# A change to a kernel

A Trainium2 kernel in raw Bass. Each change is traced through the code before it is run; then its result is given, and at the end why.

## The inputs

From the reference program:

~~~python
kernel_name = 'mk_adaln_d1_jaxref_r4_66eb12'
_drawn_inputs = setup_inputs
def setup_inputs(seed: int=0):
    np.random.seed(seed)
    _w = jnp.asarray
    def _L0_attn_setup():
        import jax, jax.numpy as jnp
        import numpy as np
        D_MODEL = 256
        N_HEADS = 16
        TOP_FACTOR = 5
        key = jax.random.key(seed)
        ks = jax.random.split(key, 9)
        B, L, D = (2, 1024, D_MODEL)
        s = 0.02
        return {'x': jax.random.normal(ks[0], (B, L, D), dtype=jnp.float32), 'Wq': jax.random.normal(ks[1], (D, D), dtype=jnp.float32) * s, 'bq': jnp.zeros((D,), dtype=jnp.float32), 'Wk': jax.random.normal(ks[2], (D, D), dtype=jnp.float32) * s, 'bk': jnp.zeros((D,), dtype=jnp.float32), 'Wv': jax.random.normal(ks[3], (D, D), dtype=jnp.float32) * s, 'bv': jnp.zeros((D,), dtype=jnp.float32), 'Wo': jax.random.normal(ks[4], (D, D), dtype=jnp.float32) * s, 'bo': jnp.zeros((D,), dtype=jnp.float32)}
    _L0_attn_in = _L0_attn_setup()
    def _L0_ffn_setup():
        import jax, jax.numpy as jnp
        import numpy as np
        H, F, E, TOPK = (256, 1024, 8, 2)
        B, S = (4, 256)
        key = jax.random.key(seed)
        ks = jax.random.split(key, 7)
        s_h = 1.0 / np.sqrt(H)
        s_f = 1.0 / np.sqrt(F)
        return {'x': jax.random.normal(ks[0], (B, S, H), dtype=jnp.float32), 'router_w': jax.random.uniform(ks[1], (H, E), jnp.float32, -s_h, s_h), 'router_b': jax.random.uniform(ks[2], (E,), jnp.float32, -s_h, s_h), 'w1': jax.random.uniform(ks[3], (E, H, F), jnp.float32, -s_h, s_h), 'b1': jax.random.uniform(ks[4], (E, F), jnp.float32, -s_h, s_h), 'w2': jax.random.uniform(ks[5], (E, F, H), jnp.float32, -s_f, s_f), 'b2': jax.random.uniform(ks[6], (E, H), jnp.float32, -s_f, s_f)}
    _L0_ffn_in = _L0_ffn_setup()
    _L0_c = _w((lambda *s: np.random.randn(*s).astype(np.float32) * 0.05)(2, 256))
    _L0_wmod = _w((lambda *s: np.random.randn(*s).astype(np.float32) * 0.05)(256, 6 * 256) * 256 ** (-0.5))
    _d = {'L0_attn_x': _L0_attn_in['x'], 'L0_attn_Wq': _L0_attn_in['Wq'], 'L0_attn_bq': _L0_attn_in['bq'], 'L0_attn_Wk': _L0_attn_in['Wk'], 'L0_attn_bk': _L0_attn_in['bk'], 'L0_attn_Wv': _L0_attn_in['Wv'], 'L0_attn_bv': _L0_attn_in['bv'], 'L0_attn_Wo': _L0_attn_in['Wo'], 'L0_attn_bo': _L0_attn_in['bo'], 'L0_ffn_router_w': _L0_ffn_in['router_w'], 'L0_ffn_router_b': _L0_ffn_in['router_b'], 'L0_ffn_w1': _L0_ffn_in['w1'], 'L0_ffn_b1': _L0_ffn_in['b1'], 'L0_ffn_w2': _L0_ffn_in['w2'], 'L0_ffn_b2': _L0_ffn_in['b2'], 'L0_c': _L0_c, 'L0_wmod': _L0_wmod}
    _x0 = _d['L0_attn_x']
    _d['L0_attn_x'] = jax.random.normal(jax.random.fold_in(jax.random.key(seed), 1), (2, 2048, 256), dtype=_x0.dtype)
    del _x0
    return _d
def setup_inputs(seed=0):
    import zlib
    import numpy as np
    out = dict(_drawn_inputs(seed))
    spreads = {'L0_attn_bq': (0.0, 0.8),
     'L0_attn_bk': (0.0, 2.0),
     'L0_attn_bv': (0.0, 0.8),
     'L0_attn_bo': (0.0, 0.321)}
    factors = {'L0_attn_Wq': 8.0,
     'L0_attn_Wk': 8.0,
     'L0_attn_Wv': 8.0,
     'L0_attn_Wo': 8.0,
     'L0_ffn_router_b': 6.604,
     'L0_ffn_b1': 26.458,
     'L0_ffn_b2': 8.0}
    for name, (base, spread) in spreads.items():
        noise = np.random.default_rng([zlib.crc32(name.encode()), seed]).standard_normal(out[name].shape)
        drawn = base * np.exp(spread * noise) if base else spread * noise
        out[name] = jnp.asarray(drawn.astype(out[name].dtype))
    for name, factor in factors.items():
        out[name] = (out[name] * factor).astype(out[name].dtype)
    return out
~~~

## The kernel

This version passes the check below. Parts that the changes do not touch are left out, as marked.

~~~python
from contextlib import ExitStack
import concourse.bass as bass
from concourse import mybir
F32 = mybir.dt.float32
BF16 = mybir.dt.bfloat16
F16 = mybir.dt.float16
I32 = mybir.dt.int32
U32 = mybir.dt.uint32
ALU = mybir.AluOpType
ACT = mybir.ActivationFunctionType
AX = mybir.AxisListType.X
P = 128
B, L, D = 2, 2048, 256
H = 16
HD = D // H
N = B * H
TPB = L // P
NT = B * TPB
# ... lines 19 to 21 left out
QT = -(-TOP // P)
# ... lines 23 to 25 left out
SEG = 4
# ... lines 27 to 30 left out
KR = TERMS * HD
E, F, TOPK = 8, 1024, 2
FB = F // P
# ... lines 34 to 40 stand in the diff
        return
    eng.wait_ge(sem, value)
def places(nc, own, block):
    sems = []
    def clear():
        nc.clear_and_free_semaphores(sems)
        nc.all_engine_barrier()
    def sem(name):
        sems.append(nc.alloc_semaphore(f"{block}_{name}"))
        return sems[-1]
# ... lines 51 to 54 left out
def pipeline(eng, stages, trips=NT):
    lag = len(stages) - 1
    def step(q, c):
        for s, stage in enumerate(stages):
            t = 4 * q + c - s
            if stage is None or isinstance(t, int) and not 0 <= t < trips:
                continue
            stage(t, (c - s) % 4)
# ... lines 63 to 73 left out
class Chain:
    def __init__(self, eng, sem, base=0):
        self.eng, self.sem, self.base, self.n = eng, sem, base, 0
    def __call__(self, ins):
        ins.then_inc(self.sem, 1)
        self.n += 1
        self.eng.wait_ge(self.sem, self.base + self.n)
def setup_block(nc, ctx, io, cst):
    with ExitStack() as own:
        sb, ps, sem = places(nc, own, "setup")
# ... lines 84 to 96 left out
        c_here, w_here, wq_here, x_here = sem("c_here"), sem("w_here"), sem("wq_here"), [sem(f"x_here{i}") for i in range(8)]
# ... lines 98 to 103 left out
        with nc.Block() as block:
            @block.sync
            def _(sp):
                with nc.allow_non_contiguous_dma(reason="512 elements of the conditioning vector"):
                    for k in range(KD):
                        sp.dma_start(c_in[:, k * B:(k + 1) * B], io["c"][:, k * P:(k + 1) * P].rearrange("b p -> p b")).then_inc(c_here, 16)
                for i in range(8):
                    sp.dma_start(x[:, 4 * i:4 * i + 4, :], xv[:, 4 * i:4 * i + 4, :]).then_inc(x_here[i], 16)
                sp.wait_ge(mod_done, 12)
                sp.dma_start(io["mod_d"], mod[:, :, :]).then_inc(mod_saved, 16)
                sp.wait_ge(mod_saved, 16)
            @block.scalar
            def _(act):
# ... lines 117 to 131 left out
            def _(pool):
                pool.memset(cst["zero"][:, :], 0.0)
                step = Chain(pool, g_step)
                pool.memset(cst["eps"][:, :], EPS).then_inc(const_done, 1)
                step(pool.memset(cst["ident"][:, :], 0.0))
                pool.affine_select(out=cst["ident"][:, :], in_=cst["ident"][:, :], compare_op=ALU.not_equal, fill=1.0,
                                   base=0, pattern=[[-1, P]], channel_multiplier=1).then_inc(const_done, 1)
                step(pool.memset(cst["identb"][:, :], 0.0))
                pool.affine_select(out=cst["identb"][:, :], in_=cst["identb"][:, :], compare_op=ALU.not_equal, fill=1.0,
                                   base=0, pattern=[[-1, P]], channel_multiplier=1).then_inc(const_done, 1)
            @block.tensor
            def _(pe):
# ... lines 144 to 160 left out
            def _(dve):
# ... lines 162 to 192 left out
def project_block(nc, ctx, io, cst):
    with ExitStack() as own:
        sb, ps, sem = places(nc, own, "project")
        R = 4
# ... lines 197 to 205 left out
        x_here = [sem(f"x_here{i}") for i in range(R)]
        v_step, xh_done, h_done, h_ps, ht_done = sem("v_step"), sem("xh_done"), sem("h_done"), sem("h_ps"), sem("ht_done")
        qkv_ps, y_done, v_done, part0_done, sq_done = sem("qkv_ps"), sem("y_done"), sem("v_done"), sem("part0_done"), sem("sq_done")
        rest_done, part1_done, part2_done, norm_done, cleared = sem("rest_done"), sem("part1_done"), sem("part2_done"), sem("norm_done"), sem("cleared")
# ... lines 210 to 218 left out
        with nc.Block() as block:
            @block.sync
            def _(sp):
                def load(t, c):
                    wait(sp, h_done, t - R + 1)
                    sp.dma_start(x[c][:, :], row_of(xv[bass.ds(t, 1)].rearrange("a p d -> p a d"), D)).then_inc(x_here[c], 16)
                def clear(t, c):
                    sp.dma_start(row_of(attn[bass.ds(t, 1)].rearrange("a p d -> p a d"), W), cst["zero"][:, 0:W]).then_inc(cleared, 16)
                pipeline(sp, [load, None, None, clear])
                sp.wait_ge(cleared, 16 * NT)
# ... lines 229 to 279 left out
            def _(pe):
# ... lines 281 to 295 left out
def select_block(nc, ctx, io, cst):
    with ExitStack() as own:
        sb, ps, sem = places(nc, own, "select")
# ... lines 299 to 312 left out
        same = sb("same", [P, P], F16)
        before = sb("before", [P, P], F16)
        p_n = ps("p_n", [P, SEGL], F32)
        p_c = ps("p_c", [P, 512], F32)
        p_t = [ps(f"p_t{i}", [P, P], F32) for i in range(SEG)]
# ... lines 318 to 322 left out
        with nc.Block() as block:
            @block.gpsimd
            def _(pool):
                step = Chain(pool, g_step)
                step(pool.memset(same[:, :], 0.0))
                for s in range(-SEG + 1, SEG):
                    step(pool.affine_select(out=same[:, :], in_=same[:, :], compare_op=ALU.not_equal, fill=1.0,
                                            base=s * N, pattern=[[-1, P]], channel_multiplier=1))
                step(pool.memset(before[:, :], 0.0))
                for s in range(1, SEG):
                    step(pool.affine_select(out=before[:, :], in_=before[:, :], compare_op=ALU.not_equal, fill=1.0,
                                            base=s * N, pattern=[[-1, P]], channel_multiplier=1))
                pool.iota(cst["slots"][:, :], [[1, TOPE]], base=0, channel_multiplier=0, allow_small_or_imprecise_dtypes=True).then_inc(const_done, 1)
            @block.tensor
            def _(pe):
# ... lines 338 to 356 left out
            def _(dve):
# ... lines 358 to 367 left out
                base = step.n
# ... lines 369 to 387 left out
                dve.scalar_tensor_tensor(out=gt[:, :], in0=nv[:, :], scalar=0.0, in1=gt[:, :], op0=ALU.add, op1=ALU.add, accum_out=cnt[:, 0:1]).then_inc(cnt_done, 1)
# ... lines 389 to 392 left out
                dve.tensor_scalar(hit[:, :], nv[:, :], -1.0, None, ALU.add).then_inc(pos_done, 1)
                dve.wait_ge(pos_ps, 1)
                pos = cst["pos"].rearrange("p (s j) n -> p s j n", s=SEG)
                for j in range(per_seg):
                    dve.tensor_copy(pos[:, :, j, :], p_t[j][:, :].rearrange("p (s n) -> p s n", s=SEG)).then_inc(v_step, 1)
                    step.n += 1
                dve.wait_ge(v_step, step.n)
def attend_block(nc, ctx, io, cst):
    with ExitStack() as own:
        sb, ps, sem = places(nc, own, "attend")
# ... lines 403 to 428 left out
        idx = [sb(f"idx{i}", [P, QT], U32) for i in range(2)]
# ... lines 430 to 438 left out
        vh_done, hot_done = sem("vh_done"), sem("hot_done")
        k_here, q_here = [sem(f"k_here{i}") for i in range(U)], [sem(f"q_here{i}") for i in range(U)]
        k_ps, k_done, gather_ps, q_done, ids_done = sem("k_ps"), sem("k_done"), sem("gather_ps"), sem("q_done"), sem("ids_done")
        a_ps, a_done, mpart_done, mrow_ps, mrow_done = sem("a_ps"), sem("a_done"), sem("mpart_done"), sem("mrow_ps"), sem("mrow_done")
# ... lines 443 to 450 stand in the diff
        def parts(n, i, s):
            return qk[:, i, bass.ds(n, 1), s, :, :].rearrange("p a r d -> p (a r d)")
        def qspan(c):
            return c * P, QTAIL if c == QT - 1 else P
        def steps(eng, run):
            for c in range(U):
                run(c, c)
            with eng.Fori(1, N // U - 1) as i:
                for c in range(U):
                    run(U * i + c, c)
            for c in range(U):
                run(N - U + c, c)
        def has(n):
            return not isinstance(n, int) or 0 <= n < N
        with nc.Block() as block:
            @block.sync
            def _(sp):
                def stack(n, u):
                    sp.wait_ge(k_done, KQ * (n + 1))
                    for at, r in STACK_K:
                        sp.dma_start(kt[u][at * HD:(at + 1) * HD, :], kt[u][r * HD:(r + 1) * HD, :]).then_inc(k_here[u], 16)
                    sp.wait_ge(q_done, n + 1)
                    for at, r, count in STACK_Q:
                        sp.dma_start(qt[u][at * HD:(at + count) * HD, :], qg[u][r * HD:(r + count) * HD, :]).then_inc(q_here[u], 16)
                steps(sp, stack)
            @block.gpsimd
            def _(pool):
# ... lines 478 to 487 left out
                for g in range(GRP):
                    step(pool.affine_select(out=fold[:, :], in_=fold[:, :], compare_op=ALU.not_equal, fill=1.0,
                                            base=-32 * g, pattern=[[-1, HD + 1]], channel_multiplier=1))
                step(pool.memset(idw[:, :], float(H)))
                pool.affine_select(out=idw[:, :], in_=idw[:, :], compare_op=ALU.not_equal, fill=float(P * H),
                                   base=-(KR + 1), pattern=[[0, 1]], channel_multiplier=1).then_inc(const_done, 1)
                def spread_v(n, u):
# ... lines 495 to 503 stand in the diff
                    for c in range(QT):
                        q0, q = qspan(c)
                        pool.indirect_dma_start(out=io["attn_d"], out_offset=bass.IndirectOffsetOnAxis(ap=idx[u % 2][0:q, c:c + 1], axis=0),
                                                in_=outs[u % 2][0:q, c, :], in_offset=None).then_inc(scattered[u % 2], 16)
# ... lines 508 to 510 left out
                def run(n, u):
                    if has(n + 3):
# ... lines 513 to 522 stand in the diff
            def _(dve):
                def one_hot(n, i0, i1):
                    if i0 == 0:
                        wait(dve, gather_ps, n)
                    for i in range(i0, i1):
                        dve.tensor_scalar(hot[:, i, :], cst["slots"][:, :], cst["pos"][:, i, bass.ds(n, 1)], None, ALU.is_equal).then_inc(hot_done, 1)
                def maximum(n, u, j):
                    c, k = divmod(j, L // CH)
                    dve.wait_ge(a_ps, NCH * n + j + 1)
                    if c < QT - 1:
                        dve.tensor_reduce(mxh[:, c, k:k + 1], p_a[(u + j) % 2][:, :], AX, ALU.max).then_inc(a_done, 1)
                    else:
                        dve.tensor_reduce(mxh[:, c, 0:1], p_a[(u + j) % 2][:, 0:KPIECE], AX, ALU.max).then_inc(a_done, 1)
                def minus_maximum(n):
                    dve.wait_ge(a_done, NCH * (n + 1))
# ... lines 538 to 549 left out
                def finish(n, u):
                    dve.wait_ge(out_ps, n + 1)
                    wait(dve, scattered[u % 2], 16 * QT * (n // 2))
# ... lines 553 to 559 left out
                    last.then_inc(out_done, 1)
# ... lines 561 to 586 left out
            def _(act):
# ... lines 588 to 590 left out
                def gathered(n, u):
# ... lines 592 to 624 left out
            def _(pe):
# ... lines 626 to 631 left out
                def gather(n, i0, i1):
                    if i0 == 0:
                        pe.wait_ge(k_done, KQ * (n + 1))
                    for i in range(i0, i1):
                        pe.wait_ge(hot_done, TPB * n + i + 1)
                        pe.matmul(p_m[0:3 * HD, 0:TOPE], parts(n, i, 0), hot[:, i, :], start=(i == 0), stop=(i == TPB - 1))
                        last = pe.matmul(p_m[KR:KR + 2, 0:TOPE], number[:, i, :], hot[:, i, :],
                                         start=(i == 0), stop=(i == TPB - 1), tile_position=(0, KR))
                    if i1 == TPB:
                        last.then_inc(gather_ps, 1)
# ... lines 642 to 727 left out
def route_block(nc, ctx, io, cst):
    with ExitStack() as own:
        sb, ps, sem = places(nc, own, "route")
# ... lines 731 to 742 left out
        at = [sb(f"at{i}", [P, D], F32) for i in range(2)]
        x2 = [sb(f"x2{i}", [P, D], F32) for i in range(4)]
# ... lines 745 to 751 left out
        p_t = [ps(f"p_t{i}", [P, 512], F32) for i in range(2)]
# ... lines 753 to 768 left out
        x2v = io["x2_d"].rearrange("(t p) d -> t p d", p=P)
        h2v = io["h2_d"].rearrange("(t p) d -> t p d", p=P)
# ... lines 771 to 779 left out
        with nc.Block() as block:
            @block.sync
            def _(sp):
# ... lines 783 to 790 left out
                def load(t, c):
# ... lines 792 to 804 left out
                def save(t, c):
                    sp.wait_ge(x2_done, t + 1)
                    sp.dma_start(x2v[bass.ds(t, 1)].rearrange("a p d -> (a p) d"), x2[c][:, :]).then_inc(x2_saved[c], 16)
# ... lines 808 to 815 left out
            def _(pe):
# ... lines 817 to 822 left out
                def turn(t, c):
# ... lines 824 to 848 left out
            def _(act):
# ... lines 850 to 863 left out
                def copy_h(t, c):
                    act.wait_ge(h2_ps, t + 1)
                    wait(act, l_ps, t - 1)
                    act.activation(h2t[c % 2][:, :], p_h[c % 2][:, 0:D], ACT.Copy).then_inc(h2t_done, 1)
                pipeline(act, [copy_at, None, deviation, None, copy_h])
            @block.gpsimd
            def _(pool):
# ... lines 871 to 874 left out
                def bias(t, c):
                    pool.wait_ge(xin_here[c], 16 * (t // 4 + 1))
                    pool.tensor_tensor(xin[c][:, :], xin[c][:, :], boga[:, bass.ds(t // TPB, 1), :].rearrange("p a d -> p (a d)"), ALU.add).then_inc(xb_done, 1)
                def modulate(t, c):
# ... lines 879 to 883 left out
                    pool.tensor_tensor(h2[c][:, :], xn[c % 2][:, :], row(t // TPB, 1), ALU.add).then_inc(h2_done, 1)
                pipeline(pool, [bias, None, None, modulate])
            @block.vector
            def _(dve):
                dve.wait_ge(const_here, 16 * (6 + E))
                def residual(t, c):
# ... lines 890 to 895 left out
                    dve.tensor_tensor(x2[c][:, :], x2[c][:, :], xin[c][:, :], ALU.add).then_inc(x2_done, 1)
                    dve.wait_ge(x2_done, t + 1)
                    one(dve.bn_stats(st[:, :], x2[c][:, :]))
                    dve.sem_inc(stats_turn, 1)
                    dve.bn_aggr(mv[c][:, :], st[:, :]).then_inc(mv_done, 1)
                def cut(t, c):
                    dve.wait_ge(whi_done, t + 1)
                    dve.scalar_tensor_tensor(out=wpart(t // 4, c, 1), in0=piece(c), scalar=WSCALE, in1=wpart(t // 4, c, 0),
                                             op0=ALU.mult, op1=ALU.subtract).then_inc(wlo_done, 1)
                def normal(t, c):
# ... lines 906 to 909 left out
                    dve.tensor_scalar(xn[c % 2][:, :], x2[c][:, :], mv[c][:, 0:1], rstd[c % 2][:, 0:1], ALU.subtract, ALU.mult).then_inc(xn_done, 1)
                def add_rb(t, c):
                    dve.wait_ge(l_ps, t + 1)
                    dve.tensor_tensor(logit[:, bass.ds(t, 1), :].rearrange("p a e -> p (a e)"), p_l[c % 2][:, 0:E], rb[:, :], ALU.add).then_inc(l_done, 1)
                pipeline(dve, [cut, residual, None, normal, None, add_rb])
        with ExitStack() as mine:
            sb, ps, sem = places(nc, mine, "slots")
# ... lines 917 to 923 left out
            keep, te, incl, excl = (sb(x_, [P, E, NT], F32) for x_ in ("keepf", "te", "incl", "excl"))
            ci = sb("ci", [P, E], I32)
            tl, ends, start, onesE = (sb(x_, [P, E], F32) for x_ in ("tl", "ends", "start", "onesE"))
            jt = sb("jt", [P, TILES, E], F32)
            et = sb("et", [P, TILES], F32)
# ... lines 929 to 953 stand in the diff
                    step(pool.memset(keep[:, :, 0], 0.0))
# ... lines 955 to 976 stand in the diff
                    act.activation(ex[:, :], dl[:, :], ACT.Exp).then_inc(ex_done, 1)
                @block.tensor
                def _(pe):
                    pe.wait_ge(const_done, 1)
                    pe.wait_ge(both_done, 1)
# ... lines 982 to 987 stand in the diff
                    wide = lambda a: a.unsqueeze(2).broadcast_to(SH)
                    dve.wait_ge(const_done, 1)
                    src = logit
                    for k in range(TOPK):
# ... lines 992 to 999 left out
                    dve.tensor_tensor(both[:, :, :], oh[0][:, :, :], oh[1][:, :, :], ALU.add).then_inc(both_done, 1)
# ... lines 1001 to 1010 left out
                    step(dve.tensor_tensor_scan(ends[:, :], onesE[:, :], tl[:, :], 0.0, ALU.mult, ALU.add))
                    step(dve.tensor_tensor(start[:, :], ends[:, :], tl[:, :], ALU.subtract))
                    step(dve.tensor_scalar(start[:, :], start[:, :], float(MT), None, ALU.mult))
                    step(dve.tensor_tensor(posn[:, :, :], pm[:, 0:NT * E].rearrange("p (t e) -> p t e", e=E), excl[:, :, :].rearrange("p e t -> p t e"), ALU.add))
                    step(dve.tensor_tensor(posn[:, :, :], posn[:, :, :], start[:, :].unsqueeze(1).broadcast_to(SH), ALU.add))
# ... lines 1016 to 1026 stand in the diff
                    step(dve.tensor_scalar(cst["expert"][:, :], et[:, :], float(E - 1), None, ALU.min))
                    dve.wait_ge(ex_done, 1)
                    g = cst["gate"]
                    step(dve.tensor_scalar(slot[:, :], ex[:, :], 1.0, None, ALU.add))
                    step(dve.reciprocal(g[:, :, 0], slot[:, :]))
                    step(dve.tensor_tensor(g[:, :, 1], ex[:, :], g[:, :, 0], ALU.mult))
def expert_block(nc, ctx, io, cst):
    with ExitStack() as own:
        sb, ps, sem = places(nc, own, "expert")
        XB = 2
        xs = [sb(f"xs{i}", [P, SUB, D], F32) for i in range(XB)]
# ... lines 1038 to 1042 left out
        ys = [sb(f"ys{i}", [P, SUB, D], F32) for i in range(2)]
        p_x = ps("p_x", [P, KD, MT], F32)
        p_1 = [ps(f"p_1{i}", [P, 2, MT], F32) for i in range(4)]
        p_2 = [ps(f"p_2{i}", [P, 512], F32) for i in range(2)]
        x_here, y_saved = [sem(f"x_here{i}") for i in range(XB)], [sem(f"y_saved{i}") for i in range(2)]
# ... lines 1048 to 1055 stand in the diff
            for j in range(3):
                body(j, j % 2)
            with eng.Fori(1, TILES // 2 - 1) as i:
                body(2 * i + 1, 1)
                body(2 * i + 2, 0)
            for j in (TILES - 2, TILES - 1):
                body(j, j % 2)
        def has(j):
# ... lines 1064 to 1087 stand in the diff
                        for k in range(KD):
                            last = pe.transpose(p_x[:, k, s * P:(s + 1) * P], xs[u][:, s, k * P:(k + 1) * P], cst["ident"][:, :])
                    last.then_inc(x_ps, 1)
# ... lines 1091 to 1103 left out
                def output(j, u, g, e):
                    s, half = divmod(g, 2)
                    if half == 0:
                        wait(pe, y_done, SUB * j + s - SUB + 1)
# ... lines 1108 to 1116 left out
                def body(j, u):
                    e = expert_of(pe, j)
                    before = expert_of(pe, j - 1) if has(j - 1) else None
                    for g in range(G):
                        hidden(j, u, g, e)
                        if has(j - 1):
                            output(j - 1, 1 - u, g, before)
                        if g == 1 and has(j + 1):
                            turn(j + 1, 1 - u)
# ... lines 1126 to 1130 left out
            def _(act):
                def high(j, u):
                    act.wait_ge(x_ps, j + 1)
                    wait(act, h_ps, G * (j - 1))
                    act.activation(xhi[u][:, :, :], p_x[:, :, :], ACT.Copy).then_inc(xhi_done, 1)
                def body(j, u):
                    e = expert_of(act, j)
                    for g in range(G):
                        act.wait_ge(h_ps, G * j + g + 1)
                        wait(act, hlo_done, G * j + g - 1)
                        for f in range(2):
                            act.activation(hr[g % 2][:, f, :], p_1[g][:, f, :], ACT.Relu, bias=cst["b1t"][:, bass.ds(e * FB + 2 * g + f, 1)],
                                           scale=1.0 / WSCALE).then_inc(relu_done, 1)
                        if g == 1 and has(j + 1):
                            high(j + 1, 1 - u)
# ... lines 1146 to 1148 left out
            def _(dve):
                def finish(j, u):
                    e = expert_of(dve, j)
# ... lines 1152 to 1164 stand in the diff
                        dve.tensor_copy(hhi[u][:, 2 * g:2 * g + 2, :], hr[g % 2][:, :, :]).then_inc(hhi_done, 1)
                        dve.wait_ge(hhi_done, G * j + g + 1)
                        dve.tensor_tensor(hlo[u][:, 2 * g:2 * g + 2, :], hr[g % 2][:, :, :], hhi[u][:, 2 * g:2 * g + 2, :], ALU.subtract).then_inc(hlo_done, 1)
                        if g == 1 and has(j + 1):
# ... lines 1169 to 1268 stand in the diff
        cst = dict(ident=sb("ident", [P, P], F32), identb=sb("identb", [P, P], BF16), eps=sb("eps", [P, 1], F32))
        with ExitStack() as att:
            sb = lambda name, shape, dt: att.enter_context(nc.sbuf_tensor(name, shape, dt))[:]
            cst.update(slots=sb("slots", [P, TOPE], F16), pos=sb("pos", [P, TPB, N], F32), zero=sb("zero", [P, B * L * D // (P * NT)], F32))
            with ExitStack() as pre:
# ... lines 1274 to 1278 left out
                cst.update(v=att.enter_context(nc.sbuf_tensor("v", [P, TPB, B, D], F32, side="right"))[:],
                           qk3=att.enter_context(nc.sbuf_tensor("qk3", [P, TPB * N * 6 * HD], BF16, side="right"))[:])
                project_block(nc, ctx, io, cst)
                select_block(nc, ctx, io, cst)
# ... lines 1283 to 1289 stand in the diff
        combine_block(nc, ctx, io, cst)
_INS = {"x": "L0_attn_x", "Wq": "L0_attn_Wq", "bq": "L0_attn_bq", "Wk": "L0_attn_Wk", "bk": "L0_attn_bk",
# ... lines 1292 to 1294 left out
def kernel(**inputs):
# ... lines 1296 to 1299 left out
    arrays, io = {}, {}
    for short, name in _INS.items():
        a = np.ascontiguousarray(inputs[name])
        arrays[f"in_{name}"] = a
        io[short] = nc.dram_tensor(f"in_{name}", a.shape, mybir.dt.from_np(a.dtype), kind="ExternalInput").ap()
    io["out"] = nc.dram_tensor("out_x", (B, L, D), F32, kind="ExternalOutput").ap()
# ... lines 1306 to 1308 left out
~~~

## The check

Each version is built for the chip and then run in the instruction-level simulator with its race detector on. The run must end, and the outputs must be finite and agree with the reference within bounds. A version can fail by a data race, a semaphore race, a deadlock, NaN or inf, wrong values, a read of memory that it has not written, or a refusal by the build. The simulator fills memory that was never written with NaN and refuses most reads of bytes that still belong to an earlier tile. The race detector takes semaphore waits and drains, with what follows from them, as order. Queue order serves between TensorE's matmuls and transposes, except in the row-tile case below; on another engine it does not order a compute instruction's write after an earlier compute instruction's read, whatever the distance. It also counts as data races, when nothing orders them, two engines on one PSUM bank and 32-partition quadrant, reads included; two matmuls from different row tiles of one tiling mode into one bank and quadrant; and two Pool instructions in which different Q7 cores both read or both write the same 16 partitions, the cores being counted from each operand's start partition. A wait on an engine's compute instruction covers its earlier compute instructions. Most reads of SBUF or PSUM bytes last written under another tensor's name are refused, padding included.

## Change 1, to the kernel above

~~~diff
--- before.py
+++ after.py
@@ -34,7 +34,8 @@
 MT = 256
 SUB = MT // P
 TILES = NT * P * TOPK // MT + E - 1
-ZW = TILES * MT * D // (N * P)
+COLS = TILES * SUB
+IDLE = TOPK * NT * P
 WSCALE = 256.0
 def wait(eng, sem, value):
     if isinstance(value, int) and value <= 0:
@@ -443,8 +444,6 @@
         b_ps, prob_done, pv_ps, pvs_done, out_ps, out_done = sem("b_ps"), sem("prob_done"), sem("pv_ps"), sem("pvs_done"), sem("out_ps"), sem("out_done")
         scattered, const_done, g_step, v_step, read_done = [sem("scattered0"), sem("scattered1")], sem("const_done"), sem("g_step"), sem("v_step"), sem("read_done")
         turn, ones_done = sem("turn"), sem("ones_done")
-        cleared = sem("cleared")
-        rows = io["xs_d"].rearrange("r d -> (r d)").rearrange("(n p c w) -> n p c w", p=P, c=3, w=ZW // 3)
         VSTEP = 7
         qk = cst["qk3"].rearrange("p (i n s r d) -> p i n s r d", n=N, s=2, r=3, d=HD)
         vn = cst["v"].rearrange("p i b (h d) -> p i (b h) d", h=H)
@@ -495,9 +494,6 @@
                     wait(pool, pv_ps, GRP * (n - U + 1))
                     pool.sem_inc(turn, 1)
                     pool.tensor_copy(vh[u][:, :, 0:HD], vn[:, :, bass.ds(n, 1), :].rearrange("p i a d -> p i (a d)")).then_inc(vh_done, 1)
-                def clear(n):
-                    pool.dma_start(rows[bass.ds(n, 1)].rearrange("a p c w -> (a p) c w"),
-                                   cst["zero"][:, 0:ZW // 3].unsqueeze(1).broadcast_to([P, 3, ZW // 3])).then_inc(cleared, 16)
                 def scatter(n, u):
                     pool.wait_ge(out_done, n + 1)
                     pool.sem_inc(turn, 1)
@@ -513,10 +509,8 @@
                         spread_v(n + 3, (u + 3) % U)
                     if has(n - 1):
                         scatter(n - 1, (u - 1) % U)
-                    clear(n)
                 steps(pool, run)
                 scatter(N - 1, U - 1)
-                pool.wait_ge(cleared, 16 * N)
                 for u in range(2):
                     pool.wait_ge(scattered[u], 16 * QT * N // 2)
             @block.vector
@@ -929,25 +923,38 @@
             slot = sb("slot", [P, NT], F32)
             ex = sb("ex", [P, NT], F32)
             dl = sb("dl", [P, NT], F32)
-            hrow = [sb(f"hrow{i}", [P, D], F32) for i in range(4)]
-            idc = [sb(f"idc{i}", [P, TOPK], U32) for i in range(4)]
+            wide2 = [P, NT, TOPK]
+            slots, lanef, colf, tilef, tokenf = (sb(x_, wide2, F32) for x_ in ("slots", "lanef", "colf", "tilef", "tokenf"))
+            coli = sb("coli", wide2, I32)
+            ramp = sb("ramp", [P, P], F32)
+            idle = sb("idle", [P, 1], F32)
+            lane1 = [sb(f"lane1{i}", [P, TOPK, P], BF16) for i in range(4)]
+            col1 = [sb(f"col1{i}", [P, TOPK, 2 * COLS], BF16) for i in range(4)]
+            idf, gef = sb("idf", [P, COLS], F32), sb("gef", [P, COLS], F32)
+            p_id = p_t[1]
+            hot_done, id_ps = sem("hot_done"), sem("id_ps")
             pm = p_t[0]
             const_done, g_step, v_step, both_done, rank_ps, dl_done, ex_done, slots_done = (
                 sem("c_done"), sem("g_step2"), sem("v_step2"), sem("both_done"), sem("rank_ps"), sem("dl_done"), sem("ex_done"), sem("slots_done"))
-            hrow_here, scattered, turn_sem, idc_done = [sem(f"hrow_here{i}") for i in range(4)], [sem(f"scat{i}") for i in range(4)], sem("turn2"), sem("idc_done")
             SHIFT = MT.bit_length() - 1
             def quads(eng, stage):
                 for c in range(4):
                     stage(c, c)
-                with eng.Fori(1, NT // 4) as q:
+                with eng.Fori(1, NT // 4 - 1) as q:
                     for c in range(4):
                         stage(4 * q + c, c)
+                for c in range(4):
+                    stage(NT - 4 + c, c)
             with nc.Block() as block:
                 @block.gpsimd
                 def _(pool):
                     step = Chain(pool, g_step)
                     pool.iota(rev[:, :, :], [[0, NT], [-1, E]], base=E, channel_multiplier=0, allow_small_or_imprecise_dtypes=True)
                     pool.iota(jt[:, :, :], [[1, TILES], [0, E]], base=0, channel_multiplier=0, allow_small_or_imprecise_dtypes=True)
+                    pool.iota(ramp[:, :], [[1, P]], base=0, channel_multiplier=0, allow_small_or_imprecise_dtypes=True)
+                    pool.iota(idle[:, :], [[0, 1]], base=IDLE + P, channel_multiplier=1, allow_small_or_imprecise_dtypes=True)
+                    pool.iota(tilef[:, :, :], [[1, NT], [NT, TOPK]], base=1, channel_multiplier=0, allow_small_or_imprecise_dtypes=True)
+                    pool.iota(tokenf[:, :, :], [[0, NT], [0, TOPK]], base=0, channel_multiplier=1, allow_small_or_imprecise_dtypes=True)
                     pool.memset(full[:, :], 1.0)
                     pool.memset(onesE[:, :], 1.0)
                     step(pool.memset(keep[:, :, :], 1.0))
@@ -955,22 +962,6 @@
                     step(pool.memset(upper[:, :], 0.0))
                     pool.affine_select(out=upper[:, :], in_=upper[:, :], compare_op=ALU.is_ge, fill=1.0, base=0,
                                        pattern=[[-1, P]], channel_multiplier=1).then_inc(const_done, 1)
-                    def scatter(t, c):
-                        pool.wait_ge(hrow_here[c], 16 * (t // 4 + 1))
-                        pool.wait_ge(idc_done, t + 1)
-                        pool.sem_inc(turn_sem, 1)
-                        for k in range(TOPK):
-                            pool.indirect_dma_start(out=io["xs_d"], out_offset=bass.IndirectOffsetOnAxis(ap=idc[c][:, k:k + 1], axis=0),
-                                                    in_=hrow[c][:, :], in_offset=None).then_inc(scattered[c], 16)
-                    quads(pool, scatter)
-                    for c in range(4):
-                        pool.wait_ge(scattered[c], 16 * TOPK * NT // 4)
-                @block.sync
-                def _(sp):
-                    def load(t, c):
-                        wait(sp, scattered[c], 16 * TOPK * (t // 4))
-                        sp.dma_start(hrow[c][:, :], h2v[bass.ds(t, 1)].rearrange("a p d -> (a p) d")).then_inc(hrow_here[c], 16)
-                    quads(sp, load)
                 @block.scalar
                 def _(act):
                     act.wait_ge(dl_done, 1)
@@ -982,6 +973,14 @@
                     flat = both[:, :, :].rearrange("p t e -> p (t e)")
                     pe.matmul(pm[:, 0:NT * E], upper[:, :], flat, start=True, stop=True)
                     pe.matmul(pm[:, NT * E:2 * NT * E], full[:, :], flat, start=True, stop=True).then_inc(rank_ps, 1)
+                    def place(t, c):
+                        pe.wait_ge(hot_done, t + 1)
+                        first, final = isinstance(t, int) and t == 0, isinstance(t, int) and t == NT - 1
+                        for k in range(TOPK):
+                            last = pe.matmul(p_id[:, 0:2 * COLS], lane1[c][:, k, :], col1[c][:, k, :],
+                                             start=(first and k == 0), stop=(final and k == TOPK - 1))
+                        last.then_inc(id_ps, 1)
+                    quads(pe, place)
                 @block.vector
                 def _(dve):
                     step = Chain(dve, v_step)
@@ -1016,11 +1015,31 @@
                     for k in range(TOPK):
                         step(dve.tensor_tensor(w[:, :, :], posn[:, :, :], oh[k][:, :, :], ALU.mult))
                         step(dve.tensor_reduce(slot[:, :], w[:, :, :], AX, ALU.add))
-                        step(dve.tensor_copy(cst["slot"][:, :, k], slot[:, :]))
-                    def copy_idx(t, c):
-                        wait(dve, scattered[c], 16 * TOPK * (t // 4))
-                        dve.tensor_copy(idc[c][:, :], cst["slot"][:, bass.ds(t, 1), :].rearrange("p a k -> p (a k)")).then_inc(idc_done, 1)
-                    quads(dve, copy_idx)
+                        step(dve.tensor_copy(slots[:, :, k], slot[:, :]))
+                    step(dve.tensor_copy(coli[:, :, :], slots[:, :, :]))
+                    step(dve.tensor_scalar(coli[:, :, :], coli[:, :, :], P.bit_length() - 1, None, ALU.arith_shift_right))
+                    step(dve.tensor_copy(colf[:, :, :], coli[:, :, :]))
+                    step(dve.scalar_tensor_tensor(out=lanef[:, :, :], in0=colf[:, :, :], scalar=-float(P), in1=slots[:, :, :], op0=ALU.mult, op1=ALU.add))
+                    def one_hots(t, c):
+                        wait(dve, id_ps, t - 3)
+                        at = lambda a, k: a[:, bass.ds(t, 1), k]
+                        for k in range(TOPK):
+                            dve.tensor_scalar(lane1[c][:, k, :], ramp[:, :], at(lanef, k), None, ALU.is_equal)
+                            dve.tensor_scalar(col1[c][:, k, 0:COLS], ramp[:, 0:COLS], at(colf, k), at(tokenf, k), ALU.is_equal, ALU.mult)
+                            last = dve.tensor_scalar(col1[c][:, k, COLS:2 * COLS], ramp[:, 0:COLS], at(colf, k), at(tilef, k), ALU.is_equal, ALU.mult)
+                        last.then_inc(hot_done, 1)
+                    quads(dve, one_hots)
+                    dve.wait_ge(id_ps, NT)
+                    code = p_id[:, COLS:2 * COLS]
+                    step(dve.tensor_scalar(idf[:, :], code, float(P), -float(P), ALU.mult, ALU.add))
+                    step(dve.tensor_tensor(idf[:, :], idf[:, :], p_id[:, 0:COLS], ALU.add))
+                    step(dve.tensor_scalar(gef[:, :], code, 0.0, idle[:, 0:1], ALU.is_equal, ALU.mult))
+                    step(dve.tensor_tensor(gef[:, :], gef[:, :], idf[:, :], ALU.add))
+                    step(dve.tensor_copy(cst["drop"][:, :], gef[:, :]))
+                    step(dve.tensor_scalar(gef[:, :], idf[:, :], float(NT * P), -float(NT * P), ALU.is_ge, ALU.mult))
+                    step(dve.tensor_tensor(gef[:, :], gef[:, :], idf[:, :], ALU.add))
+                    step(dve.tensor_scalar(gef[:, :], gef[:, :], 0.0, None, ALU.max))
+                    step(dve.tensor_copy(cst["take"][:, :], gef[:, :]))
                     tall = [P, TILES, E]
                     step(dve.tensor_tensor(jt[:, :, :], jt[:, :, :], ends[:, :].unsqueeze(1).broadcast_to(tall), ALU.is_ge))
                     step(dve.tensor_reduce(et[:, :], jt[:, :, :], AX, ALU.add))
@@ -1048,8 +1067,9 @@
         x_ps, xhi_done, xlo_done, h_ps, relu_done, hhi_done, hlo_done, y_ps, y_done = (
             sem("x_ps"), sem("xhi_done"), sem("xlo_done"), sem("h_ps"), sem("relu_done"), sem("hhi_done"), sem("hlo_done"), sem("y_ps"), sem("y_done"))
         G = FB // 2
-        xsv = io["xs_d"].rearrange("(j s p) d -> j p s d", p=P, s=SUB)
-        ysv = io["ys_d"].rearrange("(j s p) d -> j p s d", p=P, s=SUB)
+        take = [sb(f"take{i}", [P, SUB], U32) for i in range(2)]
+        drop = [sb(f"drop{i}", [P, SUB], U32) for i in range(2)]
+        take_done, turn = sem("take_done"), sem("turn")
         def expert_of(eng, j):
             return eng.value_load(cst["expert"][0:1, bass.ds(j, 1)], min_val=0, max_val=E - 1)
         def steps(eng, body):
@@ -1064,24 +1084,36 @@
             return not isinstance(j, int) or 0 <= j < TILES
         assert TILES % 2 == 1
         with nc.Block() as block:
-            @block.sync
-            def _(sp):
-                def load(j, u):
-                    wait(sp, x_ps, j - 1)
-                    sp.dma_start(xs[u][:, :, :], xsv[bass.ds(j, 1)].rearrange("a p s d -> (a p) s d")).then_inc(x_here[u], 16)
-                steps(sp, load)
             @block.gpsimd
             def _(pool):
-                def save(j, u):
+                def gather(j, u):
+                    pool.wait_ge(take_done, j + 1)
+                    wait(pool, x_ps, j - 1)
+                    pool.sem_inc(turn, 1)
+                    for s in range(SUB):
+                        pool.indirect_dma_start(out=xs[u][:, s, :], out_offset=None, in_=io["h2_d"],
+                                                in_offset=bass.IndirectOffsetOnAxis(ap=take[u][:, s:s + 1], axis=0)).then_inc(x_here[u], 16)
+                def scatter(j, u):
                     pool.wait_ge(y_done, SUB * (j + 1))
-                    pool.dma_start(ysv[bass.ds(j, 1)].rearrange("a p s d -> (a p) s d"), ys[u][:, :, :]).then_inc(y_saved[u], 16)
-                steps(pool, save)
-                pool.wait_ge(y_saved[0], 16 * (TILES + 1) // 2)
-                pool.wait_ge(y_saved[1], 16 * (TILES // 2))
+                    pool.sem_inc(turn, 1)
+                    for s in range(SUB):
+                        pool.indirect_dma_start(out=io["ys_d"], out_offset=bass.IndirectOffsetOnAxis(ap=drop[u][:, s:s + 1], axis=0),
+                                                in_=ys[u][:, s, :], in_offset=None).then_inc(y_saved[u], 16)
+                gather(0, 0)
+                gather(1, 1)
+                def body(j, u):
+                    if has(j + 2):
+                        gather(j + 2, u)
+                    if has(j - 1):
+                        scatter(j - 1, 1 - u)
+                steps(pool, body)
+                scatter(TILES - 1, 0)
+                pool.wait_ge(y_saved[0], 16 * SUB * ((TILES + 1) // 2))
+                pool.wait_ge(y_saved[1], 16 * SUB * (TILES // 2))
             @block.tensor
             def _(pe):
                 def turn(j, u):
-                    pe.wait_ge(x_here[u], 16 * ((j - u) // 2 + 1))
+                    pe.wait_ge(x_here[u], 16 * SUB * ((j - u) // 2 + 1))
                     wait(pe, xhi_done, j)
                     wait(pe, xlo_done, j)
                     for s in range(SUB):
@@ -1152,13 +1184,19 @@
                     for s in range(SUB):
                         dve.wait_ge(y_ps, SUB * j + s + 1)
                         if s == 0:
-                            wait(dve, y_saved[u], 16 * ((j - u) // 2))
+                            wait(dve, y_saved[u], 16 * SUB * ((j - u) // 2))
+                            dve.tensor_copy(drop[u][:, :], cst["drop"][:, bass.ds(SUB * j, SUB)])
                         b2 = cst["b2"][:, bass.ds(e, 1), :].rearrange("p a n -> p (a n)")
                         dve.scalar_tensor_tensor(out=ys[u][:, s, :], in0=p_2[s][:, 0:D], scalar=1.0 / WSCALE, in1=b2, op0=ALU.mult, op1=ALU.add).then_inc(y_done, 1)
+                def rows_of(j, u):
+                    wait(dve, x_here[u], 16 * SUB * ((j - u) // 2))
+                    dve.tensor_copy(take[u][:, :], cst["take"][:, bass.ds(SUB * j, SUB)]).then_inc(take_done, 1)
                 def low(j, u):
                     dve.wait_ge(xhi_done, j + 1)
                     dve.tensor_tensor(xlo[u][:, :, :], p_x[:, :, :], xhi[u][:, :, :], ALU.subtract).then_inc(xlo_done, 1)
                 def body(j, u):
+                    if has(j + 2):
+                        rows_of(j + 2, u)
                     for g in range(G):
                         dve.wait_ge(relu_done, FB * j + 2 * g + 2)
                         wait(dve, y_ps, SUB * (j - 1))
@@ -1169,100 +1207,74 @@
                             low(j + 1, 1 - u)
                     if has(j - 1):
                         finish(j - 1, 1 - u)
+                rows_of(0, 0)
+                rows_of(1, 1)
                 low(0, 0)
                 steps(dve, body)
                 finish(TILES - 1, 0)
 def combine_block(nc, ctx, io, cst):
     with ExitStack() as own:
         sb, ps, sem = places(nc, own, "combine")
-        R = 4
-        got = [[sb(f"got{c}{k}", [P, D], F32) for k in range(TOPK)] for c in range(R)]
-        idc = [sb(f"idx{i}c", [P, TOPK], U32) for i in range(R)]
-        x2 = [sb(f"x2c{i}", [P, D], F32) for i in range(R)]
-        s1 = [sb(f"s1{i}", [P, D], F32) for i in range(R)]
-        out = [sb(f"out{i}", [P, D], F32) for i in range(R)]
-        idc_done, turn_sem, x2_here, gathered = sem("idc_done3"), sem("turn3"), [sem(f"x2_here{i}") for i in range(R)], [sem(f"gathered{i}") for i in range(R)]
-        s1_done, s2_done, s3_done, out_done, stored = sem("s1_done"), sem("s2_done"), sem("s3_done"), sem("out_done3"), [sem(f"stored{i}") for i in range(R)]
-        x2v = io["x2_d"].rearrange("(t p) d -> t p d", p=P)
-        outv = io["out"].rearrange("b (t p) d -> (b t) p d", p=P)
-        def quads(eng, stage):
-            for c in range(R):
-                stage(c, c)
-            with eng.Fori(1, NT // R) as q:
-                for c in range(R):
-                    stage(R * q + c, c)
+        R, PT = 4, 2
+        pairs = NT // PT
+        ya, yb, x2, out = ([sb(f"{x_}{i}", [P, PT, D], F32) for i in range(R)] for x_ in ("ya", "yb", "x2", "out"))
+        here, stored = [sem(f"here{i}") for i in range(R)], [sem(f"stored{i}") for i in range(R)]
+        x2_here = [sem(f"x2_here{i}") for i in range(R)]
+        a_done, sum_done, gb_done, out_done = sem("a_done"), sem("sum_done"), sem("gb_done"), sem("out_done")
+        pair = lambda a: a.rearrange("(t c p) d -> t p c d", p=P, c=PT)
+        x2v = pair(io["x2_d"])
+        yv = pair(io["ys_d"][0:IDLE, :])
+        outv = io["out"].rearrange("b (t c p) d -> (b t) p c d", p=P, c=PT)
+        at = lambda v, t: v[bass.ds(t, 1)].rearrange("a p c d -> (a p) c d")
         with nc.Block() as block:
             @block.sync
             def _(sp):
                 def load(t, c):
+                    wait(sp, sum_done, t - R + 1)
+                    sp.dma_start(ya[c][:, :, :], at(yv, t)).then_inc(here[c], 16)
+                    sp.dma_start(yb[c][:, :, :], at(yv, t + pairs)).then_inc(here[c], 16)
                     wait(sp, out_done, t - R + 1)
-                    sp.dma_start(x2[c][:, :], x2v[bass.ds(t, 1)].rearrange("a p d -> (a p) d")).then_inc(x2_here[c], 16)
-                quads(sp, load)
-            @block.gpsimd
-            def _(pool):
-                def gather(t, c):
-                    pool.wait_ge(idc_done, t + 1)
-                    wait(pool, s2_done, t - R + 1)
-                    pool.sem_inc(turn_sem, 1)
-                    for k in range(TOPK):
-                        pool.indirect_dma_start(out=got[c][k][:, :], out_offset=None, in_=io["ys_d"],
-                                                in_offset=bass.IndirectOffsetOnAxis(ap=idc[c][:, k:k + 1], axis=0)).then_inc(gathered[c], 16)
-                quads(pool, gather)
+                    sp.dma_start(x2[c][:, :, :], at(x2v, t)).then_inc(x2_here[c], 16)
+                pipeline(sp, [load], pairs)
             @block.scalar
             def _(act):
                 def scale(t, c):
-                    act.wait_ge(gathered[c], 16 * TOPK * (t // R + 1))
-                    wait(act, s3_done, t - R + 1)
-                    act.activation(s1[c][:, :], got[c][0][:, :], ACT.Copy, scale=cst["gate"][:, bass.ds(t, 1), 0]).then_inc(s1_done, 1)
+                    act.wait_ge(here[c], 32 * (t // R + 1))
+                    for u in range(PT):
+                        last = act.activation(ya[c][:, u, :], ya[c][:, u, :], ACT.Copy, scale=cst["gate"][:, bass.ds(PT * t + u, 1), 0])
+                    last.then_inc(a_done, 1)
                 def store(t, c):
                     act.wait_ge(out_done, t + 1)
-                    act.dma_start(outv[bass.ds(t, 1)].rearrange("a p d -> (a p) d"), out[c][:, :]).then_inc(stored[c], 16)
-                scale(0, 0)
-                scale(1, 1)
-                for t in range(2, R):
-                    scale(t, t)
-                    store(t - 2, t - 2)
-                with act.Fori(1, NT // R) as q:
-                    for c in range(R):
-                        scale(R * q + c, c)
-                        store(R * q + c - 2, (c - 2) % R)
-                for t in range(NT - 2, NT):
-                    store(t, t % R)
+                    act.dma_start(at(outv, t), out[c][:, :, :]).then_inc(stored[c], 16)
+                pipeline(act, [scale, None, store], pairs)
                 for c in range(R):
-                    act.wait_ge(stored[c], 16 * NT // R)
+                    act.wait_ge(stored[c], 16 * pairs // R)
             @block.vector
             def _(dve):
-                def idx(t, c):
-                    wait(dve, gathered[c], 16 * TOPK * (t // R))
-                    dve.tensor_copy(idc[c][:, :], cst["slot"][:, bass.ds(t, 1), :].rearrange("p a k -> p (a k)")).then_inc(idc_done, 1)
                 def add_up(t, c):
+                    dve.wait_ge(a_done, t + 1)
+                    for u in range(PT):
+                        last = dve.scalar_tensor_tensor(out=ya[c][:, u, :], in0=yb[c][:, u, :], scalar=cst["gate"][:, bass.ds(PT * t + u, 1), 1],
+                                                        in1=ya[c][:, u, :], op0=ALU.mult, op1=ALU.add)
+                    last.then_inc(sum_done, 1)
+                def times_gb(t, c):
                     wait(dve, stored[c], 16 * (t // R))
-                    dve.wait_ge(s1_done, t + 1)
-                    dve.scalar_tensor_tensor(out=s1[c][:, :], in0=got[c][1][:, :], scalar=cst["gate"][:, bass.ds(t, 1), 1], in1=s1[c][:, :],
-                                             op0=ALU.mult, op1=ALU.add).then_inc(s2_done, 1)
-                    dve.wait_ge(s2_done, t + 1)
-                    gb = cst["mod2"][:, bass.ds(t // TPB, 1), 3 * D:4 * D].rearrange("p a d -> p (a d)")
-                    dve.tensor_tensor(out[c][:, :], s1[c][:, :], gb, ALU.mult).then_inc(s3_done, 1)
-                    dve.wait_ge(x2_here[c], 16 * (t // R + 1))
-                    dve.wait_ge(s3_done, t + 1)
-                    dve.tensor_tensor(out[c][:, :], out[c][:, :], x2[c][:, :], ALU.add).then_inc(out_done, 1)
-                for c in range(R):
-                    idx(c, c)
-                for c in range(R):
-                    add_up(c, c)
-                    idx(R + c, c)
-                with dve.Fori(1, NT // R - 1) as q:
-                    for c in range(R):
-                        add_up(R * q + c, c)
-                        idx(R * q + R + c, c)
-                for t in range(NT - R, NT):
-                    add_up(t, t % R)
+                    dve.wait_ge(sum_done, t + 1)
+                    gb = cst["mod2"][:, bass.ds(t // (TPB // PT), 1), 3 * D:4 * D].broadcast_to([P, PT, D])
+                    dve.tensor_tensor(out[c][:, :, :], ya[c][:, :, :], gb, ALU.mult).then_inc(gb_done, 1)
+                pipeline(dve, [add_up, times_gb], pairs)
+            @block.gpsimd
+            def _(pool):
+                def add_x2(t, c):
+                    pool.wait_ge(gb_done, t + 1)
+                    pool.wait_ge(x2_here[c], 16 * (t // R + 1))
+                    pool.tensor_tensor(out[c][:, :, :], out[c][:, :, :], x2[c][:, :, :], ALU.add).then_inc(out_done, 1)
+                pipeline(pool, [None, add_x2], pairs)
 def build_program(nc, io):
     with ExitStack() as ctx:
         sb = lambda name, shape, dt: ctx.enter_context(nc.sbuf_tensor(name, shape, dt))[:]
         io["attn_d"] = nc.dram_tensor("attn_d", (B * L * H, HD), F32).ap()
-        io["xs_d"] = nc.dram_tensor("xs_d", (TILES * MT, D), F32).ap()
-        io["ys_d"] = nc.dram_tensor("ys_d", (TILES * MT, D), F32).ap()
+        io["ys_d"] = nc.dram_tensor("ys_d", (IDLE + P, D), F32).ap()
         io["x2_d"] = nc.dram_tensor("x2_d", (B * L, D), F32).ap()
         io["h2_d"] = nc.dram_tensor("h2_d", (B * L, D), F32).ap()
         io["mod_d"] = nc.dram_tensor("mod_d", (P, B, 6 * D), F32).ap()
@@ -1283,7 +1295,7 @@
             attend_block(nc, ctx, io, cst)
         sb = lambda name, shape, dt: ctx.enter_context(nc.sbuf_tensor(name, shape, dt))[:]
         cst.update(mod2=sb("mod2", [P, B, 4 * D], F32), b1t=sb("b1t", [P, E * FB], F32), b2=sb("b2", [P, E, D], F32),
-                   slot=sb("slot_u", [P, NT, TOPK], U32), gate=sb("gate", [P, NT, TOPK], F32), expert=sb("expert", [P, TILES], I32),
+                   take=sb("take", [P, COLS], U32), drop=sb("drop", [P, COLS], U32), gate=sb("gate", [P, NT, TOPK], F32), expert=sb("expert", [P, TILES], I32),
                    w1=sb("w1", [P, E, KD, 2, F], F16), w2=sb("w2", [P, E, FB, 2, D], F16))
         route_block(nc, ctx, io, cst)
         expert_block(nc, ctx, io, cst)
~~~

### Trace

**Step 1. Hunks in order.**
- Constants: `ZW` goes. NT=32, so TILES=32·128·2/256+7=39, `COLS`=78, `IDLE`=8192.
- `attend_block`: semaphore `cleared`, view `rows`, the Pool `clear` DMAs and their final wait go.
- Slots part of `route_block`: `hrow`, `idc` and the row scatter into `xs_d` go. One-hot tiles `lane1`, `col1`, the accumulator `p_id = p_t[1]`, and `hot_done`, `id_ps` come in. `quads` gets a peeled tail. `cst["take"]` and `cst["drop"]` are built.
- `expert_block`: rows are gathered from `h2_d` by `take[u]` and scattered into `ys_d` by `drop[u]`, with `x_here`, `y_saved` counted in 16·SUB.
- `combine_block`: rewritten in pairs of tiles, with `ya`, `yb`, `x2`, `out` in rings of 4 and stages on SP, ScalarE, VectorE and Pool.
- `build_program`: `xs_d` goes, `ys_d` has 8320 rows, `slot` becomes `take` and `drop`.

**Step 2. Does removing `clear` lose an initialisation?** It zeroed `xs_d`, which no longer exists. `cst["zero"]` is still used for `attn` in `project_block`. The waits that went were on `cleared` only, whose sole readers went too.

**Step 3. Index arithmetic.** For slot value v, `coli` is v>>7 and `lanef` is v−128·col. For tile t and choice k the matmul puts p in column col and 1+t+32k in column 78+col, on partition lane. Both are at most 127, exact in BF16, and each slot gets one token. A filled slot gives `idf`=128·(t+32k)+p, at most 8191. An empty slot has code 0 and `idf`=−128; adding `idle`=8192+128+p gives 8192+p, below 8320. `take` subtracts 4096 for k=1 and clamps −128 to 0, so every row is valid in the 4096-row `h2_d`.

**Step 4. `p_id` and the rings.** 156 fp32 columns are 624 bytes, inside one 2 KiB bank. `start` is true only for t=0, k=0; `stop` only for t=31, k=1. The peeled `quads` runs t=0..3, then q=1..6 for t=4..27, then 28..31. `one_hots` waits `id_ps >= t-3`: t=4 needs 1, t=31 needs 28, the completion of `place(t-4)`. `place` waits `hot_done >= t+1`, whose increment sits on the last of the VectorE writes. VectorE reads `p_id` only after `dve.wait_ge(id_ps, NT)`, with one PSUM tensor per instruction. `ramp`, `idle`, `tilef`, `tokenf` are written by Pool before the instruction that raises `const_done`, which VectorE waits for.

**Step 5. Expert input ring.** `rows_of(j)` waits `x_here[u] >= 32*((j-u)//2)`: 32 at j=2, 608 at j=38, so the earlier gather has finished reading `take[u]`. `gather(j)` waits `take_done >= j+1` and `x_ps >= j-1`; the transposes of tile j−2 are over before `xs[u]` is rewritten. PE waits for 32·((j−u)//2+1), the full count of both DMAs; no later gather adds to that semaphore before VectorE has passed the previous total. Pool prefetches 0 and 1, then `gather(j+2)` before `scatter(j-1)`, and VectorE calls `rows_of(j+2)` before its other work of tile j; no wait cycle appears.

**Step 6. Expert output.** `finish` waits `y_saved[u]` at 32·((j−u)//2) before rewriting `drop[u]` and `ys[u]`. The final totals are 640 for 20 even tiles and 608 for 19 odd ones, matching.

Can two scatters hit the same row? Of 9984 slots 8192 are filled, so 1792 are empty. In a wholly empty tile, s=0 and s=1 both name rows 8192..8319, with no wait between the two DMAs. The Trainium skill's DMA page states that two DMAs through one engine are not ordered. These rows are never read (`yv` stops at `IDLE`), so values survive. Whether the detector follows indirect destinations row by row cannot be read from the code. This stays a possible DRAM race.

**Step 7. Combine, reuse of `ya`.** SP's `load(t,c)` reads
`wait(sp, sum_done, t - R + 1)` and then issues the DMA into `ya[c]`. `sum_done` is raised by the last `scalar_tensor_tensor` in `add_up`, which writes the sum back into `ya[c]`. Is that the last use of `ya[c]`? It is not: `times_gb` afterwards runs
`dve.tensor_tensor(out[c][:, :, :], ya[c][:, :, :], gb, ALU.mult).then_inc(gb_done, 1)`.

First reuse, t=4, c=0. SP needs `sum_done >= 1`, raised by `add_up(0)`. Before it, `load(0)` to `load(3)` wait for nothing on `out_done`, since t−3 ≤ 0. VectorE's pipeline order is `add_up(0)`, `add_up(1)`, `times_gb(0)`. So once `sum_done` is 1, SP may write new rows of `ys_d` into `ya0` while `times_gb(0)` has yet to read the sum from `ya0`.

**Step 8. Does any other wait close it?** In `load(4)` the wait `out_done >= 1`, which would imply `times_gb(0)` through `gb_done`, comes after the two `ya`/`yb` DMAs and guards only `x2`. In the middle, t=8: the preceding `load(7)` waited `out_done >= 4`, covering tiles 0..3, while `load(8)` overwrites the buffer of tile 4 and needs `times_gb(4)`. `sum_done >= 5` covers `add_up(4)` only. At t=15 the preceding wait is `out_done >= 11`, covering tiles 0..10, and tile 11 is the one reused. The gap recurs for t=4..15. Queue order on VectorE says nothing about the DMA, and `times_gb` itself sets nothing that SP waits for beforehand.

`yb[c]` is different: its last reader is `add_up`, so `sum_done` is sufficient there.

**Step 9. Remaining combine places.** `out[c]` is protected by `wait(dve, stored[c], 16 * (t // R))`; Pool's in-place add waits `gb_done` and `x2_here`; the store waits `out_done`. `x2[c]` is freed by `out_done >= t-3`. `here[c]` at 32·(t//4+1) is the full count of two DMAs. The `gb` broadcast selects batch t//8, correct for 16 pairs. The inner lines of `pipeline` are left out; printed stage order suffices.

**Step 10. Weighing.** Operands look legal and the index building holds together. The idle-row writes are a race only if indirect rows are tracked. The `ya` reuse is an ordinary write against an unfinished read with no ordering path, present on every trip from t=4, and it may also corrupt values if the DMA lands early. The forecast is a data race report.

Verdict before the run: it fails with a data race (chance of passing: 5 in 100).

### Result

The version failed with a data race.

~~~text
RaceCondition: Single-core race (core 0)
WRITE(ys_d) without proper synchronization with prior op WRITE(ys_d) that updates expert_y_saved1 to 208, but this WRITE only waited on expert_y_saved1 >= 192 since its last clear or decrement (668 increments before that are not counted). Both are SDMA packets (numbered per (queue, engine) ring, over the whole run, in the order their producers registered them): prior is packet #188 on SWDGE queue 0 (qPoolDynamic) engine 6; current is packet #189 on SWDGE queue 0 (qPoolDynamic) engine 6: same ring (engine 6), but no packet from #188 up to (not including) #189 carries DMB or WB, and a bit on the [cut]
Prior Instruction I-9444 :  PL DMACopy out=[dt.float32@ys_d_set:[[256, 8320], [1, 256]]] in=[dt.float32@expert_ys1_set:[[512, 128], [1, 256]], dt.uint32@expert_drop1_set:[[2, 128], [1, 1]], R[Pool_last_index_9442]] queue=qPoolDynamic mode=Copy oob_is_err=True cce_op=AluOpType.bypass single_packet=False ant_dge_precooked=False  update:S[expert_y_saved1]+=16
Current Instruction I-9447 :  PL DMACopy out=[dt.float32@ys_d_set:[[256, 8320], [1, 256]]] in=[dt.float32@expert_ys1_set+256:[[512, 128], [1, 256]], dt.uint32@expert_drop1_set+1:[[2, 128], [1, 1]], R[Pool_last_index_9445]] queue=qPoolDynamic mode=Copy oob_is_err=True cce_op=AluOpType.bypass single_packet=False ant_dge_precooked=False  update:S[expert_y_saved1]+=16
~~~

## Trying a fix

Step 6 found this: I-9444 and I-9447 are the `s=0` and `s=1` scatters of tile 13 (`expert_y_saved1` 208 against 192), whose empty slots share idle rows. Neighbouring tiles can collide too, so every slot needs its own row. Step 7's early reuse of `ya` is also mended.

~~~diff
--- before.py
+++ after.py
@@ -928,5 +928,4 @@
             coli = sb("coli", wide2, I32)
             ramp = sb("ramp", [P, P], F32)
-            idle = sb("idle", [P, 1], F32)
             lane1 = [sb(f"lane1{i}", [P, TOPK, P], BF16) for i in range(4)]
             col1 = [sb(f"col1{i}", [P, TOPK, 2 * COLS], BF16) for i in range(4)]
@@ -953,5 +952,5 @@
                     pool.iota(jt[:, :, :], [[1, TILES], [0, E]], base=0, channel_multiplier=0, allow_small_or_imprecise_dtypes=True)
                     pool.iota(ramp[:, :], [[1, P]], base=0, channel_multiplier=0, allow_small_or_imprecise_dtypes=True)
-                    pool.iota(idle[:, :], [[0, 1]], base=IDLE + P, channel_multiplier=1, allow_small_or_imprecise_dtypes=True)
+                    pool.iota(gef[:, :], [[P, COLS]], base=IDLE + P, channel_multiplier=1, allow_small_or_imprecise_dtypes=True)
                     pool.iota(tilef[:, :, :], [[1, NT], [NT, TOPK]], base=1, channel_multiplier=0, allow_small_or_imprecise_dtypes=True)
                     pool.iota(tokenf[:, :, :], [[0, NT], [0, TOPK]], base=0, channel_multiplier=1, allow_small_or_imprecise_dtypes=True)
@@ -1034,5 +1033,5 @@
                     step(dve.tensor_scalar(idf[:, :], code, float(P), -float(P), ALU.mult, ALU.add))
                     step(dve.tensor_tensor(idf[:, :], idf[:, :], p_id[:, 0:COLS], ALU.add))
-                    step(dve.tensor_scalar(gef[:, :], code, 0.0, idle[:, 0:1], ALU.is_equal, ALU.mult))
+                    step(dve.scalar_tensor_tensor(out=gef[:, :], in0=code, scalar=0.0, in1=gef[:, :], op0=ALU.is_equal, op1=ALU.mult))
                     step(dve.tensor_tensor(gef[:, :], gef[:, :], idf[:, :], ALU.add))
                     step(dve.tensor_copy(cst["drop"][:, :], gef[:, :]))
@@ -1231,5 +1230,5 @@
             def _(sp):
                 def load(t, c):
-                    wait(sp, sum_done, t - R + 1)
+                    wait(sp, gb_done, t - R + 1)
                     sp.dma_start(ya[c][:, :, :], at(yv, t)).then_inc(here[c], 16)
                     sp.dma_start(yb[c][:, :, :], at(yv, t + pairs)).then_inc(here[c], 16)
@@ -1275,5 +1274,5 @@
         sb = lambda name, shape, dt: ctx.enter_context(nc.sbuf_tensor(name, shape, dt))[:]
         io["attn_d"] = nc.dram_tensor("attn_d", (B * L * H, HD), F32).ap()
-        io["ys_d"] = nc.dram_tensor("ys_d", (IDLE + P, D), F32).ap()
+        io["ys_d"] = nc.dram_tensor("ys_d", (IDLE + COLS * P, D), F32).ap()
         io["x2_d"] = nc.dram_tensor("x2_d", (B * L, D), F32).ap()
         io["h2_d"] = nc.dram_tensor("h2_d", (B * L, D), F32).ap()
~~~

An empty slot now goes to row 8192+128·col+p, at most 18175 of 18176 rows, so no two scatters share a row. The values stay exact in fp32, and Pool fills `gef` before `const_done`. `gb_done >= t-3` places the `ya` load after `times_gb(t-4)`, whose own wait on `stored[c]` concerns older stores, so no cycle arises. The remaining risks are the comparison in `scalar_tensor_tensor` and a fault that the stopped run never reached. Chance of passing: 85 in 100.

The patched version passed the check.

The reported race is gone, and the run reports no other; the version was not run on a chip. The patch cures the fault. "every slot needs its own row" is too strong: tiles two apart are already ordered, since `finish` waits on `y_saved[u]`. It costs a larger `ys_d`, and the `yb` refill, for which `sum_done` sufficed, now waits for `times_gb` too. No run tested the `gb_done` hunk alone.

## Why change 1 failed

What decides is that a write after an earlier write is not ordered within one ring. By the Trainium skill's DMA page only the completion semaphore gives that order, and `scatter` issues both DMAs in `for s in range(SUB)` with no wait between. Before the change, `save` wrote whole disjoint tiles of `ys_d`, so no two DMAs shared a row.

On a chip this pair harms nothing: `yv` reads `io["ys_d"][0:IDLE, :]` only, so no idle row is used.

The trace in hindsight. The forecast of a data race came true, but step 10 put the `ya` reuse of steps 7 and 8 ahead of the reported pair, which step 6 kept as "a possible DRAM race". Step 6 reasoned only from "a wholly empty tile", while tile 13 lies among the at least 32 used tiles (8192/256). It is likely an expert's last tile with fewer than 128 tokens: its `s=1` column is then empty and shares idle lanes with `s=0`. The result settles step 6's doubt: indirect destinations are checked, and the stop at tile 13, not earlier, suggests that actual rows are followed.

The `ya` fault lies in a later block, which the failing run did not reach. By the code it is real, and it does not rest on the left-out lines of `pipeline`: `times_gb` itself waits for `sum_done >= t + 1`, so its read of `ya[c]` always comes after the increment that frees SP. The patched version does not have it, but its pass does not show that the old wait would have been reported.

To carry over. When padding slots are scattered to dump rows, check that two scatters in flight together never share a dump row, partly filled tiles included, even if no one reads it. When a buffer is reused in place, the refill must wait for its last reader.
